# A change to a kernel

A Trainium2 kernel in raw Bass. Each change is traced through the code before it is run; then its result is given, and at the end why.

## The inputs

From the reference program:

~~~python
kernel_name = 'mk_hybrid_d1_jaxref_r4_de6e15'
~~~

The reference program's inputs, by name, type and shape:

~~~text
L0_attn_a_x: float32 [8, 512, 256]
L0_attn_a_ln1_g: float32 [256]
L0_attn_a_ln1_b: float32 [256]
L0_attn_a_ln2_g: float32 [256]
L0_attn_a_ln2_b: float32 [256]
L0_attn_a_rms_w: float32 [256]
L0_attn_a_in_proj_w: float32 [256, 512]
L0_attn_a_conv_w: float32 [256, 4]
L0_attn_a_conv_b: float32 [256]
L0_attn_a_x_proj_w: float32 [256, 96]
L0_attn_a_dt_proj_w: float32 [64, 256]
L0_attn_a_dt_proj_b: float32 [256]
L0_attn_a_A_log: float32 [256, 16]
L0_attn_a_D_param: float32 [256]
L0_attn_a_out_proj_w: float32 [256, 256]
L0_attn_a_ffn_w1: float32 [256, 1024]
L0_attn_a_ffn_b1: float32 [1024]
L0_attn_a_ffn_w2: float32 [1024, 256]
L0_attn_a_ffn_b2: float32 [256]
L0_attn_b_w_att_val: float32 [16, 16, 16]
L0_attn_b_wv_w: float32 [256, 256]
L0_attn_b_wv_b: float32 [256]
L0_attn_b_out_w: float32 [256, 256]
L0_attn_b_out_b: float32 [256]
L0_ffn_wf: float32 [256, 256]
L0_ffn_uf: float32 [256, 256]
L0_ffn_bf: float32 [256]
L0_ffn_wi: float32 [256, 256]
L0_ffn_ui: float32 [256, 256]
L0_ffn_bi: float32 [256]
L0_ffn_wc: float32 [256, 256]
L0_ffn_uc: float32 [256, 256]
L0_ffn_bc: float32 [256]
L0_ffn_wo: float32 [256, 256]
L0_ffn_uo: float32 [256, 256]
L0_ffn_bo: float32 [256]
L0_ffn_in_c: float32 [256]
~~~

## The kernel

This version passes the check below. Parts that the changes do not touch are left out, as marked.

~~~python
import numpy as np
import concourse.bass as bass
from concourse import mybir
from contextlib import ExitStack
F32 = mybir.dt.float32
BF16 = mybir.dt.bfloat16
ALU = mybir.AluOpType
ACT = mybir.ActivationFunctionType
AXIS = mybir.AxisListType
P = 128
D = 256
NB, L = 8, 512
NT = L // P
NF = D // P
NS = 16
SG = 4
EB = P // SG
NJ = D // EB
TAPS = 4
RANK = 64
HID = 4 * D
NH, HD = 16, 16
HU = NH // 2
VW = 32
EPS = 1e-5
VEC = {}
# ... lines 27 to 29 left out
NVEC = sum(w for _, w in VEC.values())
ROWS = ["ln1_g", "ln1_b", "ffn_b2", "bo"]
ATT_ROWS = ["wv_b", "out_b"]
OPS = {
# ... lines 34 to 41 left out
def marks(after):
    for mark in after:
        if isinstance(mark, list):
            yield from marks(mark)
        elif mark is not None:
            yield mark
def op(name, *operands, **modes):
    return name, operands, modes
def size(ap):
    return int(np.prod(ap.shape[1:]))
# ... lines 52 to 67 left out
    def __init__(self, queue, issues, after, sem, by):
        self.queue, self.issues, self.after, self.sem, self.by = queue, issues, after, sem, by
    def start(self):
        return max([self.queue.free] + [Queue.due.get(m, 0.0) for m in marks(self.after)])
# ... lines 72 to 96 left out
    def __init__(self, sem, slow=1.0, least=0.0):
        self.sem, self.count, self.passed, self.steps, self.least = sem, 0, {}, [], least
        self.free, self.slow = 0.0, slow
    def waits(self, after):
        need = {}
        for mark in marks(after):
            s, v = mark
            if v > self.passed.get(s, 0):
                need[s] = max(need.get(s, 0), v)
        return list(need.items())
    def do(self, issue, *after):
        return Step(self, [issue], after, self, 1)
    def quiet(self, issue, *after):
        return Step(self, [issue], after, None, 0)
    def group(self, issues, *after):
        return Step(self, issues, after, self, 1)
    def emit(self, eng):
        for need, issue, sem, by in self.steps:
            for s, v in need:
                eng.wait_ge(s, v)
            name, operands, modes = issue
            ins = OPS[name](eng)(*operands, **modes)
            if sem is not None:
                ins.then_inc(sem, by)
class Arrival:
    issued, free = 0.0, 0.0
    def __init__(self, sem):
        self.sem, self.count = sem, 0
    def load(self, queue, out, in_, *after):
        return Step(queue, [op("dma_start", out, in_)], after, self, 16)
class Ring:
    def __init__(self, items):
        self.items = [(x, None) for x in items]
    def take(self):
        return self.items.pop(0)
    def give(self, item, *marks):
        self.items.append((item, list(marks)))
WAIT = "wait"
def grab(ring):
    while not ring.items:
        yield WAIT
    return ring.take()
def until(there):
    while not there():
        yield WAIT
class Stream:
    def __init__(self, steps):
        self.steps, self.step, self.over, self.handicap = steps, WAIT, False, 0.0
    def go(self, mark=None):
        try:
            self.step = self.steps.send(mark)
        except StopIteration:
            self.over = True
# ... lines 150 to 168 left out
def build(nc, t_in, out):
    ctx = ExitStack()
    with ctx:
        sem = lambda name: ctx.enter_context(nc.semaphore(name))
        Queue.due, Arrival.issued, Arrival.free = {}, 0.0, 0.0
        pe, act, dve, sp = (Queue(sem(n)) for n in ("pe_done", "act_done", "dve_done", "sp_done"))
        pool = Queue(sem("pool_done"), 2.05, 950.0)
        arrive = lambda name: Arrival(sem(name))
        ARENA = 53180
        arena = ctx.enter_context(nc.sbuf_tensor("arena", [P, ARENA], F32))
# ... lines 179 to 193 left out
        psum = ctx.enter_context(nc.psum_tensor("psum", [P, 8, L], F32))
        bank = lambda i: psum[:, i, :]
        dram = lambda name, shape, dt: nc.dram_tensor(name, shape, dt, kind="Internal").ap()
# ... lines 197 to 199 left out
        part_dram = [dram(f"parts{i}", (2, 3, D, L), BF16) for i in range(2)]
# ... lines 201 to 220 left out
        row = lambda name: rows[:, ROWS.index(name), :]
        over_tiles = lambda r: r.unsqueeze(1).to_broadcast([P, NT, D])
# ... lines 223 to 232 left out
        xc = [sb(NF, L) for _ in range(2)]
# ... lines 234 to 243 left out
        dd_out = sb(NF, 2, L)
        NSLOT = 6
        ddb = sb(NSLOT, 2, L)
        bcb = [sb(2, 2, L) for _ in range(2)]
# ... lines 248 to 254 left out
        on = sb(NT, HU * HD)
# ... lines 256 to 267 left out
        cuo = sb(NT, D)
        x2 = [sb(NT, D) for _ in range(3)]
        x_ring = Ring([sb(NT * D) for _ in range(4)])
        tmp2 = Ring([sb(NT * D) for _ in range(3)])
# ... lines 272 to 274 left out
        parts = [sb(3, NF, L, dt=BF16) for _ in range(2)]
# ... lines 276 to 278 left out
        tok = lambda v: v.rearrange("p (t d) -> p t d", t=NT)
        feat = lambda v: v.rearrange("p (f t) -> p f t", f=NF)
        load = w_small.load
# ... lines 282 to 286 left out
        small_ready = load(sp, rows, t_in["rows"].partition_broadcast(P)).now()
# ... lines 288 to 306 left out
        def start_state(*after):
            z = pool.do(op("memset", c_state, 0.0), *after).now()
            for f in range(NF):
                z = pool.do(op("tensor_scalar", c_state[:, f, :], c_state[:, f, :], col("in_c", f), None, ALU.add), z, small_ready).now()
            return z
        def normalise(src, dst, ready, which, free=None):
            st, m, r = stats[which], mv[which], rstd[which]
            for t in range(NT):
                a = yield dve.do(op("bn_stats", st[:, t, :], src[:, t, :]), ready)
            for t in range(NT):
                b_ = yield dve.do(op("bn_aggr", m[:, t, :], st[:, t, :]), a)
            c = yield dve.do(op("tensor_scalar", r.unsqueeze(2), m[:, :, 1:2], EPS, None, ALU.add), b_)
            c = yield pool.do(op("tensor_tensor", r, r, neg_half, ALU.pow), c, minus_half)
            for t in range(NT):
                d_ = yield dve.do(op("tensor_scalar", dst[:, t, :], src[:, t, :], m[:, t, 0:1], r[:, t:t + 1],
                                                           ALU.subtract, ALU.mult), c, free)
            return d_
        def turn(src, f, ready, to, free):
            return pe.group([op("transpose", to[:, t * P:(t + 1) * P], src[:, t, f * P:(f + 1) * P], ident)
                             for t in range(NT)], ready, free, small_ready)
        def product(outs, *after):
            for o, terms in outs:
                for k, (l, r) in enumerate(terms):
                    issue = op("matmul", o, l, r, start=k == 0, stop=k == len(terms) - 1)
                    done = yield (pe.do if k == len(terms) - 1 else pe.quiet)(issue, *after)
            return done
        def halves(v):
            return v.rearrange("p (u d) -> p u d", u=2)
        def token_halves():
            return [slice(0, 2), slice(2, 4)]
        def token_product(ps, tiles, lhsT, rhs, *after):
            return product([(halves(ps)[:, t - tiles.start, :], [(lhsT[:, k, t * P:(t + 1) * P], rhs[:, k, :]) for k in range(NF)])
                            for t in range(tiles.start, tiles.stop)], *after)
        def gate_step(b, x_new, ready, x_give, banks, tmp, state, xwo_arrive, xwo_out):
# ... lines 341 to 360 left out
            for g, (fn, sc) in [(1, (ACT.Tanh, 0.5)), (2, (ACT.Tanh, 1.0)), (0, (ACT.Tanh, 0.5))]:
                gt, free = yield from grab(tmp)
                for f in range(NF):
                    ps, ps_free = yield from grab(banks)
                    w = slice(g * D + f * P, g * D + (f + 1) * P)
                    mm = yield from product([(ps, [(wx[:, k, w], feat(xrT)[:, k, :]) for k in range(NF)]
                                              + [(uh[:, k, w], c_state[:, k, :]) for k in range(NF)])],
                                            xrT_done, ps_free, gate_ready, state["c"])
                    bias = half_bias[:, 2 * g + f:2 * g + f + 1] if g < 2 else col("bc", f)
                    done = yield act.do(op("activation", feat(gt)[:, f, :], ps, fn, bias=bias, scale=sc), mm, free, made_bias)
                    banks.give(ps, done)
                gates.append((gt, done))
                if g == 2:
                    (gi, i_ok), (gc, c_ok) = gates
                    d_ = yield dve.do(op("scalar_tensor_tensor", feat(gi), feat(gi), 1.0, feat(gc), ALU.add, ALU.mult), i_ok, c_ok)
                    tmp.give(gc, d_)
            tmp.give(xrT, mm)
            gf, f_ok = gates[2]
            a = yield dve.do(op("scalar_tensor_tensor", feat(gf), feat(gf), 1.0, c_state, ALU.add, ALU.mult), f_ok, state["c"])
            s = yield dve.do(op("tensor_tensor", gf, gf, gi, ALU.add), a, d_)
            state["c"] = yield dve.do(op("tensor_scalar", c_state, feat(gf), 0.5, None, ALU.mult), s, mm)
            for gt in (gf, gi):
                tmp.give(gt, state["c"])
        y_banks = [bank(0), bank(1)]
        banks1 = Ring([bank(i) for i in range(2, 8)])
        zeros = pool.do(op("memset", c_state, 0.0)).now()
        cleared = [act.do(op("activation", x, c_state[:, 0, :], ACT.Copy), zeros).now() for x, _ in banks1.items]
        banks1.items = [(x, [m]) for (x, _), m in zip(banks1.items, cleared)]
        state = {"c": start_state(cleared), "sent": []}
        bc_sent, bc_in = [arrive(f"bc_out{i}") for i in range(2)], [arrive(f"bc_in{i}") for i in range(2)]
        dd_sent, dd_in = arrive("dd_out"), [arrive(f"dd_in{i}") for i in range(NSLOT)]
        x_sent = [arrive(f"x_sent{i}") for i in range(2)]
        xwo_sent = [arrive(f"xwo_sent{i}") for i in range(2)]
        S = {"xc": {}, "sz": {}, "xh": {}, "xb2": {}, "dd": {}, "bc": {}, "y_free": [None] * NF, "scans": 0, "yT": {}, "du": {}, "fed": [], "scanned": [], "z": {}, "xi": {}, "convs": 0, "dd_read": {},
             "bc_read": {}, "xi_free": None, "dbc_free": None, "dd_out_free": None, "xc_free": [None, None],
             "sz_free": [None, None], "xh_free": [None, None], "ddb_free": [None] * NSLOT, "bcb_free": [None, None],
             "x_sent": {}, "bc_src": {}, "dd_src": {}, "bcb_freed": [-1, -1],
             "dd_loads": 0, "dd_used": 0, "backs": 0, "back_loads": 0, "outs": 0, "x_back_free": None, "xh_read": {}, "xh_back_free": None, "gates": 0}
        xh_sent = [arrive(f"xh_sent{i}") for i in range(4)]
        back_in = arrive("back_in")
        def back_loads():
            for b in range(NB):
                yield from until(lambda: b in S["xh"] and S["backs"] == b)
                yield back_in.load(sp, x_back, t_in["x"][b].rearrange("(t p) d -> p t d", p=P), S["x_back_free"])
                S["x_back"] = yield back_in.load(sp, xh_back, xh_dram[b % 4].rearrange("t p d -> p t d"), S["xh"][b], S["xh_back_free"])
                S["xh_read"][b] = S["x_back"]
                S["back_loads"] = b + 1
        def x_fetches():
            for b in range(1, NB):
                yield from until(lambda: b - 1 in S["xh"])
                x_loads[b] = yield load_x(b, S["xh"][b - 1])
        def mamba_front(b):
            i = b % 2
            yield from until(lambda: b in x_loads)
            x_ok = x_loads[b]
            xn_ok = yield from normalise(x_front, x_front, x_ok, 0)
            h, f2 = yield from grab(tmp)
            h0_ok = yield from normalise(x_front, tok(h), xn_ok, 0, f2)
            hg_ok = yield pool.do(op("tensor_tensor", tok(h), tok(h), over_tiles(row("ln1_g")), ALU.mult), h0_ok, small_ready)
            h_ok = yield pool.do(op("tensor_tensor", tok(h), tok(h), over_tiles(row("ln1_b")), ALU.add), hg_ok)
            xh_ok = yield pool.do(op("tensor_tensor", x_front, x_front, tok(h), ALU.add), h_ok)
            S["xh"][b] = yield xh_sent[b % 4].load(sp, xh_dram[b % 4].rearrange("t p d -> p t d"), x_front, xh_ok, S["xh_read"].get(b - 4))
            mT, f3 = yield from grab(tmp)
            for t in range(NT):
                q = yield dve.do(op("tensor_tensor_reduce", out=tok(mT)[:, t, :], in0=tok(h)[:, t, :], in1=tok(h)[:, t, :],
                                    scale=1.0, scalar=0.0, op0=ALU.mult, op1=ALU.add,
                                    accum_out=rstd[0][:, t:t + 1]), h_ok, f3)
            q = yield dve.do(op("tensor_scalar", rstd[0], rstd[0], 1.0 / D, EPS, ALU.mult, ALU.add), q)
            q = yield pool.do(op("tensor_tensor", rstd[0], rstd[0], neg_half, ALU.pow), q)
            for t in range(NT):
                m_ok = yield dve.do(op("tensor_scalar", tok(h)[:, t, :], tok(h)[:, t, :], rstd[0][:, t:t + 1], None, ALU.mult),
                                    q, xh_ok)
            for f in range(NF):
                ps, pf = yield from grab(banks1)
                turned = yield turn(tok(h), f, m_ok, ps, pf)
                mT_ok = yield act.do(op("activation", feat(mT)[:, f, :], ps, ACT.Copy, scale=col("rms_w", f)), turned, q)
                banks1.give(ps, mT_ok)
            tmp.give(h, turned)
            for part in range(2):
                if part == 0:
                    yield from until(lambda: S["convs"] >= b)
                else:
                    yield from until(lambda: S["outs"] >= b - 1)
                for f in range(NF):
                    ps, pf = yield from grab(banks1)
                    mm = yield from product([(ps, [(w_in[:, k, part * D + f * P:part * D + (f + 1) * P], feat(mT)[:, k, :])
                                                   for k in range(NF)])], mT_ok, pf, mamba_ready)
                    if part == 0:
                        xi_ok = ok = yield act.do(op("activation", xi_pad[:, f, TAPS - 1:], ps, ACT.Copy), mm, S["xi_free"], zero_pad)
                    else:
                        z_ok = ok = yield act.do(op("activation", sz[i][:, f, :], ps, ACT.Copy, scale=0.5), mm, S["sz_free"][i])
                    banks1.give(ps, ok)
            tmp.give(mT, mm)
            S["z"][b], S["xi"][b] = z_ok, xi_ok
        def mamba_middle(b):
# ... lines 456 to 458 left out
            for f in range(NF):
                w = lambda k, f=f: conv_half[:, f * TAPS + k:f * TAPS + k + 1]
                c_ok = yield dve.do(op("tensor_scalar", feat(cv)[:, f, :], xi_pad[:, f, TAPS - 1:], w(TAPS - 1),
                                                                  conv_half[:, 8 + f:9 + f], ALU.mult, ALU.add), xi_ok, fc, made_conv)
                for k in range(TAPS - 1):
                    c_ok = yield dve.do(op("scalar_tensor_tensor", feat(cv)[:, f, :], xi_pad[:, f, k:k + L], w(k),
                                                                                  feat(cv)[:, f, :], ALU.mult, ALU.add), c_ok)
            S["xi_free"] = c_ok
            S["convs"] = b + 1
            th, tz = dd_out[:, :, 0, :], dd_out[:, :, 1, :]
            th_ok = yield act.do(op("activation", th, feat(cv), ACT.Tanh), c_ok, S["dd_out_free"])
            tz_ok = yield act.do(op("activation", tz, sz[i], ACT.Tanh), z_ok, S["dd_out_free"])
            xc_ok = yield dve.do(op("scalar_tensor_tensor", xc[i], th, 1.0, feat(cv), ALU.add, ALU.mult), th_ok, S["xc_free"][i])
            tmp_middle.give(cv, xc_ok)
            S["sz"][b] = yield dve.do(op("scalar_tensor_tensor", sz[i], tz, 1.0, sz[i], ALU.add, ALU.mult), tz_ok)
            ps, pf = yield from grab(banks1)
            nr = RANK + 2 * NS
            mm = yield from product([(ps[0:nr, :], [(w_xp[:, k, :], xc[i][:, k, :]) for k in range(NF)])], xc_ok, pf)
            dbc_ok = yield act.do(op("activation", dbc[0:nr, :], ps[0:nr, :], ACT.Copy), mm, S["dbc_free"])
            banks1.give(ps, dbc_ok)
            sent = yield bc_sent[i].load(sp, bc_dram[i], dbc[RANK:nr, :], dbc_ok, S["bc_read"].get(b - 2))
            src = bc_dram[i].rearrange("(c s q g) t -> s q c g t", c=2, s=SG, q=2)
            S["bc_src"][b] = (src, sent)
            v, fv = yield from grab(tmp_middle)
            for f in range(NF):
                ps, pf = yield from grab(banks1)
                mm = yield from product([(ps, [(w_dt[0:RANK, f * P:(f + 1) * P], dbc[0:RANK, :])])], dbc_ok, pf)
                v_ok = yield act.do(op("activation", feat(v)[:, f, :], ps, ACT.Identity, bias=col("dt_b", f)), mm, fv)
                banks1.give(ps, v_ok)
            S["dbc_free"] = [mm, sent]
            u, fu = yield from grab(tmp_middle)
            ln, w_ = dd_out[:, :, 0, :], dd_out[:, :, 1, :]
            a_ok = yield dve.do(op("scalar_tensor_tensor", u, v, -1.0, v, ALU.mult, ALU.min), v_ok, fu)
            u_ok = yield act.do(op("activation", u, u, ACT.Exp), a_ok)
            w_ok = yield dve.do(op("tensor_scalar", w_, feat(u), 1.0, -1.0, ALU.add, ALU.add), u_ok, S["sz"][b])
            ln_ok = yield act.do(op("activation", ln, feat(u), ACT.Ln, bias=1.0), u_ok, xc_ok)
            r_ok = yield dve.do(op("tensor_tensor", w_, feat(u), w_, ALU.subtract), w_ok)
            s_ok = yield dve.do(op("tensor_tensor", ln, ln, w_, ALU.add), r_ok, ln_ok)
            d_ok = yield dve.do(op("scalar_tensor_tensor", ln, feat(v), 0.0, ln, ALU.max, ALU.add), s_ok)
            tmp_middle.give(u, r_ok, ln_ok)
            tmp_middle.give(v, d_ok)
            S["du"][b] = du_ok = yield pool.do(op("tensor_tensor", dd_out[:, :, 1, :], dd_out[:, :, 0, :], xc[i], ALU.mult), d_ok)
            sent = yield dd_sent.load(sp, dd_dram[i].rearrange("(f p) c t -> p f c t", p=P), dd_out, d_ok, du_ok, S["dd_read"].get(b - 2))
            S["dd_out_free"] = sent
            S["dd_src"][b] = sent
        def bc_spread():
            for b in range(NB):
                for q in range(2):
                    yield from until(lambda: b in S["bc_src"] and S["bcb_freed"][q] == b - 1)
                    src, sent = S["bc_src"][b]
                    for s in range(SG):
                        got = yield bc_in[q].load(sp, bcb[q][s * EB:(s + 1) * EB], src[s, q].partition_broadcast(EB), sent,
                                                  S["bcb_free"][q])
                    S["bc"][b, q] = got
                    S["bc_read"].setdefault(b, []).append(got)
        def dd_spread():
            for n in range(NB * NJ):
                b, j, place = n // NJ, n % NJ, n % NSLOT
                yield from until(lambda: n < S["dd_used"] + NSLOT and b in S["dd_src"])
                for s in range(SG):
                    got = yield dd_in[place].load(sp, ddb[s * EB:(s + 1) * EB, place, :, :],
                                                  dd_dram[b % 2][j * EB:(j + 1) * EB], S["dd_src"][b], S["ddb_free"][place])
                S["dd"][b, j] = got
                S["dd_read"].setdefault(b, []).append(got)
        def scan_feed(b):
            for f in range(NF):
                for q in range(2):
                    for jj in range(NJ // NF):
                        j = f * (NJ // NF) + jj
                        place = (b * NJ + j) % NSLOT
                        yield from until(lambda: (b, j) in S["dd"] and (b, q) in S["bc"])
                        hb, fh = yield from grab(hb_ring)
                        bx_ok = yield pool.do(op("tensor_tensor", hb, ddb[:, place, 1:2, :].to_broadcast([P, 2, L]),
                                                 bcb[q][:, 0, :, :], ALU.mult), S["dd"][b, j], S["bc"][b, q], fh)
                        dA, fa = yield from grab(dA_ring)
                        for g in range(2):
                            ai = j * SG + 2 * q + g
                            dA_ok = yield act.do(op("activation", dA[:, g, :], ddb[:, place, 0, :], ACT.Exp,
                                                    scale=A_neg[:, ai:ai + 1]), S["dd"][b, j], fa, made_A)
                        if q == 1:
                            S["ddb_free"][place] = [dA_ok, bx_ok]
                            S["dd_used"] += 1
                        S["fed"].append((dA, dA_ok, hb, bx_ok))
        def mamba_scan(b):
            i = b % 2
            for f in range(NF):
                for q in range(2):
                    held = []
                    for jj in range(NJ // NF):
                        yield from until(lambda: S["fed"])
                        dA, dA_ok, hb, bx_ok = S["fed"].pop(0)
                        for g in range(2):
                            h_ok = yield dve.do(op("tensor_tensor_scan", hb[:, g, :], dA[:, g, :], hb[:, g, :], 0.0,
                                                   ALU.mult, ALU.add), dA_ok, bx_ok)
                        dA_ring.give(dA, h_ok)
                        hc_ok = yield dve.do(op("tensor_tensor", hb, hb, bcb[q][:, 1, :, :], ALU.mult), h_ok)
                        held.append((hb, hc_ok))
                    if f == NF - 1:
                        S["bcb_free"][q], S["bcb_freed"][q] = hc_ok, b
                    S["scanned"].append((b, f, q, held))
        def mamba_sum(b):
            i = b % 2
            for f in range(NF):
                for q in range(2):
                    yield from until(lambda: S["scanned"])
                    _, _, _, held = S["scanned"].pop(0)
                    y_ok = yield pe.group([op("matmul", y_banks[f][jj * EB:(jj + 1) * EB, :], sel, hb[:, g, :],
                                              start=(q == 0 and g == 0), stop=(q == 1 and g == 1))
                                           for g in range(2) for jj, (hb, _) in enumerate(held)],
                                          [m for _, m in held], S["y_free"][f], small_ready)
                    for hb, _ in held:
                        hb_ring.give(hb, y_ok)
                a = yield dve.do(op("scalar_tensor_tensor", xc[i][:, f, :], xc[i][:, f, :], col("D", f), y_banks[f],
                                    ALU.mult, ALU.add), y_ok, S["du"][b])
                S["y_free"][f] = a
                S["yT"][b] = yield dve.do(op("tensor_tensor", xc[i][:, f, :], xc[i][:, f, :], sz[i][:, f, :], ALU.mult), a)
            S["sz_free"][i] = S["yT"][b]
            S["scans"] = b + 1
        def mamba_back(b):
# ... lines 578 to 580 left out
            for tiles in token_halves():
                ps, pf = yield from grab(banks1)
                mm = yield from token_product(ps, tiles, xc[i], w_out, S["yT"][b], pf)
                x1_ok = yield dve.do(op("tensor_tensor", xh_back[:, tiles, :], halves(ps), xh_back[:, tiles, :], ALU.add), mm, loaded)
                banks1.give(ps, x1_ok)
            S["xc_free"][i] = mm
            S["outs"] = b + 1
            h2, f2 = yield from grab(tmp_back)
            h2_ok = yield from normalise(xh_back, tok(h2), x1_ok, 1, f2)
            xb2_ok = yield pool.do(op("tensor_tensor", x_back, x_back, over_tiles(row("ffn_b2")), ALU.add), loaded)
            s_ok = yield pool.do(op("tensor_tensor", x_back, x_back, xh_back, ALU.add), x1_ok, xb2_ok)
            S["xh_back_free"] = [s_ok, h2_ok]
            hT, f3 = yield from grab(tmp_back)
            for f in range(NF):
                ps, pf = yield from grab(banks1)
                turned = yield turn(tok(h2), f, h2_ok, ps, pf)
                hT_ok = yield act.do(op("activation", feat(hT)[:, f, :], ps, ACT.Identity, scale=col("ln2_g", f),
                                        bias=col("ln2_b", f)), turned, f3)
# ... lines 599 to 603 left out
            nh = HID // P
            r, fr = yield from grab(tmp_back)
            r_free = [fr, fr]
            def second(c, r_ok):
                for t in range(NT):
                    done = yield (pe.do if t == NT - 1 else pe.quiet)(
                        op("matmul", halves(acc[t // 2][0])[:, t % 2, :], feat(r)[:, c % 2, t * P:(t + 1) * P], w2[:, c, :],
                           start=(c == 0 and t % 2 == 0), stop=(c == nh - 1), skip_group_check=True), r_ok, acc[0][1], acc[1][1])
                r_free[c % 2] = done
# ... lines 613 to 624 left out
            for tiles, (ps, _) in zip(token_halves(), acc):
                x_ok = yield dve.do(op("tensor_tensor", x_back[:, tiles, :], halves(ps), x_back[:, tiles, :], ALU.add), mm2, s_ok)
                banks1.give(ps, x_ok)
            sent = yield x_sent[i].load(sp, x_dram[0][b].rearrange("t p d -> p t d"), x_back, x_ok)
            S["x_sent"][b] = sent
            S["x_new"] = x_ok
        def fronts():
            for b in range(NB):
                yield from mamba_front(b)
        def middles():
            for b in range(NB):
                yield from until(lambda: b in S["z"])
                yield from mamba_middle(b)
        def feeds():
            for b in range(NB):
                yield from scan_feed(b)
        def scans():
            for b in range(NB):
                yield from mamba_scan(b)
        def sums():
            for b in range(NB):
                yield from mamba_sum(b)
        def backs():
            for b in range(NB):
                yield from until(lambda: S["scans"] > b)
                yield from mamba_back(b)
                yield from until(lambda: S["backs"] > b)
        def gates():
            for b in range(NB):
                yield from until(lambda: b in S["x_sent"])
                def give(mark):
                    S["backs"], S["x_back_free"] = b + 1, [mark, S["x_sent"][b]]
                yield from gate_step(b, x_back, S["x_new"], give, banks1, tmp_gate, state, xwo_sent, xwo_dram[0])
                S["gates"] = b + 1
        def final_state(banks, *after):
            for tiles in token_halves():
                ps, pf = yield from grab(banks)
                mm = yield from token_product(ps, tiles, c_state, uo, state["c"], pf)
                done = yield dve.do(op("tensor_tensor", cuo[:, tiles, :], halves(ps),
                                       row("bo").unsqueeze(1).to_broadcast([P, 2, D]), ALU.add), mm, *after)
                banks.give(ps, done)
            state["cuo"], state["c_read"] = done, mm
        def first_final_state():
            yield from until(lambda: S["gates"] == NB and early)
            yield from final_state(banks1, early)
        qk_rows = {"q": [0, 0, 1, 1, 0, 2], "k": [0, 1, 0, 1, 2, 0]}
        nrow = 6 * HD
        NU = 2 * NB
        x2_in, xwo_in = [arrive(f"x2_in{i}") for i in range(2)], [arrive(f"xwo_in{i}") for i in range(2)]
        part_sent = [arrive(f"part_sent{i}") for i in range(2)]
        qk_in = [arrive(f"qk_in{i}") for i in range(3)]
        nm_sent, nm_in = arrive("max_sent"), [arrive(f"max_in{i}") for i in range(3)]
        x3_sent = [arrive(f"x3_sent{i}") for i in range(2)]
        xwo2_sent = [arrive(f"xwo2_sent{i}") for i in range(2)]
        first_sent = state["sent"]
        early = []
        everything = []
        T = {"x2": {}, "x2_free": [early] * 3, "parts_free": [early, early], "v": {}, "v_free": [early] * 2,
             "qk_free": [early] * 3, "qk": {}, "part": {}, "part_read": {}, "nm": {}, "nm_free": everything,
             "nm_read": {}, "ot_free": [everything] * 2, "on_free": everything, "oT_free": everything, "mx_free": [everything] * 2,
             "x3": {}, "x_sent": {}, "rden_free": everything, "x_loaded": {}, "ready": {}, "out_loaded": {},
             "v_used": 0, "scored": [], "shifted": [], "weights": [], "ots": [], "exps": 0, "gates": 0, "ends": 0}
        def counts(queues, arrivals):
            return [(x.sem, x.count) for x in queues] + [(a.sem, a.count) for a in arrivals]
        def prepare():
            yield from until(lambda: S["scans"] == NB)
            early.extend(counts([act, dve, pool, pe], [*x_in, *xh_sent, dd_sent, *dd_in, *bc_sent, *bc_in]))
            T["y_banks"] = list(early)
            yield w_att.load(sp, w_v, kn(t_in["w_v"]), early)
            yield w_att.load(sp, att_rows, t_in["att_rows"].partition_broadcast(P), early)
            yield w_att.load(sp, w_o, kn(t_in["w_o"]), early)
            T["ready"]["w"] = yield w_att.load(sp, w_q, t_in["w_q"].rearrange("p (f m) -> p f m", f=NF), early)
            for i in range(2):
                v_set = yield pool.do(op("memset", v_sb[i], 0.0), early)
                T["ready"]["v"] = yield pool.do(op("memset", v_sb[i][:, :, :, HD:HD + 1], 1.0), v_set)
            for i in range(3):
                T["ready"]["ones"] = yield dve.do(op("memset", kp[i][nrow:nrow + 3], 1.0), early)
        def x2_fetches(first, last):
            yield from until(lambda: early)
            for b in range(first, last):
                xs, fs = yield from grab(x_ring)
                xw, fw = yield from grab(x_ring)
                xs_ok = yield x2_in[b % 2].load(sp, tok(xs), x_dram[0][b].rearrange("t p d -> p t d"), fs, early, S["x_sent"][b])
                xw_ok = yield xwo_in[b % 2].load(sp, tok(xw), xwo_dram[0][b].rearrange("t p d -> p t d"), fw, early, first_sent[b])
                T["x_loaded"][b] = xs, xs_ok, xw, xw_ok
        weave(fronts(), backs(), dd_spread(), gates(), feeds(), scans(), sums(), middles(),
              x2_fetches(0, 2), first_final_state(), bc_spread(), x_fetches(), back_loads(), prepare())
        everything.extend(counts([act, dve, pool, pe], [*x_sent, *xwo_sent]))
        state["sent"] = []
        cuo_ok = state["cuo"]
        att_ready, v_set, k_ones = T["ready"]["w"], T["ready"]["v"], T["ready"]["ones"]
        max_banks, st_banks, pv_banks, banks2 = (Ring([]) for _ in range(4))
        max_banks.items = [(x, T["y_banks"]) for x in y_banks]
        banks2.items, st_banks.items, pv_banks.items = banks1.items[0:3], banks1.items[3:5], banks1.items[5:6]
        p_ring.items = [(x, everything) for x, _ in p_ring.items]
        tmp2.items = [(x, early) for x, _ in tmp2.items]
        tmp3.items = [(x, everything) for x, _ in tmp3.items]
        def second_start():
            z = yield pool.do(op("memset", c_state, 0.0), state["c_read"])
            for f in range(NF):
                z = yield pool.do(op("tensor_scalar", c_state[:, f, :], c_state[:, f, :], col("in_c", f), None, ALU.add), z)
            state["c"], T["started"] = z, True
        def attend_front(b):
            i, i3 = b % 2, b % 3
            yield from until(lambda: b in T["x_loaded"])
            xs, xs_ok, xw, xw_ok = T["x_loaded"][b]
            a = yield pool.do(op("tensor_tensor", tok(xw), tok(xw), cuo, ALU.add), xw_ok, cuo_ok)
            a = yield act.do(op("activation", xw, xw, ACT.Tanh), a)
            x2_ok = yield pool.do(op("tensor_tensor", x2[i3], tok(xs), tok(xw), ALU.add), a, xs_ok, T["x2_free"][i3])
            x_ring.give(xs, x2_ok)
            x_ring.give(xw, x2_ok)
            xa, fa = yield from grab(tmp2)
            xa_ok = yield from normalise(x2[i3], tok(xa), x2_ok, 0, fa)
            T["x2"][b] = yield pool.do(op("tensor_tensor", x2[i3], x2[i3], over_tiles(att_rows[:, 1, :]), ALU.add), xa_ok, att_ready)
            xaT, fx = yield from grab(tmp2)
            for f in range(NF):
                ps, pf = yield from grab(banks2)
                turned = yield turn(tok(xa), f, xa_ok, ps, pf)
                k_ok = yield dve.do(op("tensor_copy", feat(xaT)[:, f, :], ps), turned, fx)
                banks2.give(ps, k_ok)
            tmp2.give(xa, turned)
            q, fq = yield from grab(tmp2)
            for f in range(NF):
                ps, pf = yield from grab(banks2)
                mm = yield from product([(ps, [(w_q[:, f, :], feat(xaT)[:, f, :])])], k_ok, pf, att_ready)
                q_ok = yield act.do(op("activation", feat(q)[:, f, :], ps, ACT.Copy), mm, fq)
                banks2.give(ps, q_ok)
            for tiles in token_halves():
                ps, pf = yield from grab(banks2)
                mm = yield from token_product(ps, tiles, feat(xaT), w_v, k_ok, pf)
                for t in range(tiles.start, tiles.stop):
                    v_ok = yield dve.do(op("tensor_tensor", v_sb[i][:, t, :, 0:HD],
                                           halves(ps)[:, t - tiles.start, :].rearrange("p (h e) -> p h e", e=HD),
                                           att_rows[:, 0, :].rearrange("p (h e) -> p h e", e=HD), ALU.add),
                                        mm, att_ready, v_set, T["v_free"][i])
                banks2.give(ps, v_ok)
            T["v"][b] = v_ok
            for n, (src, ok) in enumerate([(q, q_ok), (xaT, k_ok)]):
                pt = parts[n]
                r, fr = yield from grab(tmp2)
                a = yield dve.do(op("tensor_copy", pt[:, 0, :, :], feat(src)), ok, T["parts_free"][n])
                a = yield pool.do(op("tensor_tensor", feat(r), feat(src), pt[:, 0, :, :], ALU.subtract), a, fr)
                a = yield dve.do(op("tensor_copy", pt[:, 1, :, :], feat(r)), a)
                a = yield pool.do(op("tensor_tensor", pt[:, 2, :, :], feat(r), pt[:, 1, :, :], ALU.subtract), a)
                tmp2.give(r, a)
                tmp2.give(src, a, mm)
                sent = None
                for c in range(3):
                    sent = yield part_sent[i].load(sp, part_dram[i][n, c].rearrange("(f p) t -> p f t", p=P), pt[:, c], a, T["part_read"].get(b - 2))
                T["parts_free"][n] = sent
            T["part"][b] = sent
        def fetches():
            for u in range(NU):
                yield from until(lambda: u // 2 in T["part"] and u < T["exps"] + 3)
                b, f, s = u // 2, u % 2, u % 3
                for n, (name, dst) in enumerate([("q", qp[s]), ("k", kp[s])]):
                    for r, c in enumerate(qk_rows[name]):
                        got = yield qk_in[s].load(sp, dst[r * HD:(r + 1) * HD],
                                                  part_dram[b % 2][n, c, f * P:(f + 1) * P, :].rearrange("(h e) t -> e h t", e=HD),
                                                  T["part"][b], T["qk_free"][s])
                T["qk"][u] = got
                if f == 1:
                    T["part_read"][b] = [T["qk"][u - 1], got]
        def attend_scores(u):
            s = u % 3
            for h in range(HU):
                for t in range(NT):
                    ps, pf = yield from grab(max_banks)
                    mm = yield from product([(ps, [(qp[s][0:nrow, h, t * P:(t + 1) * P], kp[s][0:nrow, h, :])])], T["qk"][u], pf)
                    T["scored"].append((ps, mm))
        def attend_max(u):
            s, m = u % 3, mx[u % 2]
            for n in range(HU * NT):
                yield from until(lambda: T["scored"])
                ps, mm = T["scored"].pop(0)
                m_ok = yield dve.do(op("tensor_reduce", m[:, n:n + 1], ps, AXIS.X, ALU.max), mm, T["mx_free"][u % 2])
                max_banks.give(ps, m_ok)
            ps, pf = yield from grab(max_banks)
            n = HU * NT
            turned = yield pe.do(op("transpose", ps[0:n, 0:P], m, ident), m_ok, pf)
            T["mx_free"][u % 2] = turned
            a = yield dve.do(op("tensor_scalar", nm[0:n, :], ps[0:n, 0:P], -1.0, None, ALU.mult), turned, T["nm_free"])
            max_banks.give(ps, a)
            for c in range(3):
                a = yield dve.do(op("tensor_copy", nm_parts[0:n, c, :], nm[0:n, :]), a, T["nm_free"])
                if c < 2:
                    a = yield dve.do(op("tensor_tensor", nm[0:n, :], nm[0:n, :], nm_parts[0:n, c, :], ALU.subtract), a)
            sent = yield nm_sent.load(sp, max_dram[u % 2].rearrange("c r t -> r c t"), nm_parts[0:n], a, T["nm_read"].get(u - 2))
            T["nm_free"] = sent
            T["nm"][u] = yield nm_in[s].load(sp, qp[s][nrow:nrow + 3, :, :], max_dram[u % 2].rearrange("c (h r) t -> c h (r t)", h=HU), sent)
            T["nm_read"][u] = T["nm"][u]
        def attend_exp(u):
            s = u % 3
            for q in range(2):
                for kt in range(NT):
                    held = []
                    for h in range(q * 4, q * 4 + 4):
                        st, sf = yield from grab(st_banks)
                        mm = yield from product([(st, [(kp[s][0:nrow + 3, h, kt * P:(kt + 1) * P], qp[s][0:nrow + 3, h, :])])],
                                                T["nm"][u], T["qk"][u], k_ones, sf)
                        T["shifted"].append((st, mm))
            T["qk_free"][s] = mm
            T["exps"] = u + 1
        def attend_exp2(u):
            for n in range(2 * NT):
                held = []
                for _ in range(4):
                    yield from until(lambda: T["shifted"])
                    st, mm = T["shifted"].pop(0)
                    pt, pf = yield from grab(p_ring)
                    p_ok = yield act.do(op("activation", pt, st, ACT.Exp, scale=HD ** -0.5), mm, pf)
                    st_banks.give(st, p_ok)
                    held.append((pt, p_ok))
                T["weights"].append(held)
# ... lines 839 to 857 left out
        def attend_end(u):
# ... lines 859 to 861 left out
            for tiles in token_halves():
# ... lines 863 to 868 left out
                for t in range(tiles.start, tiles.stop):
                    on_ok = yield dve.do(op("tensor_tensor", on[:, t, :].rearrange("p (h e) -> p h e", e=HD),
                                            p5[:, t - tiles.start, :, 0:HD],
                                            rden[:, t, :].unsqueeze(2).to_broadcast([P, HU, HD]), ALU.mult), r_ok, T["on_free"])
                banks2.give(ps, on_ok)
            T["ot_free"][u % 2] = turned
# ... lines 875 to 877 left out
            T["on_free"] = turned
            oT_ok = yield act.do(op("activation", oT[:, f, :], ps, ACT.Copy), turned, T["oT_free"] if f == 0 else None)
            banks2.give(ps, oT_ok)
            if f == 0:
                T["oT_half"] = oT_ok
                return
            i3 = b % 3
            for tiles in token_halves():
                ps, pf = yield from grab(banks2)
                mm = yield from token_product(ps, tiles, oT, w_o, oT_ok, T["oT_half"], pf)
                x3_ok = yield dve.do(op("tensor_tensor", x2[i3][:, tiles, :], halves(ps), x2[i3][:, tiles, :], ALU.add), mm, T["x2"][b])
                banks2.give(ps, x3_ok)
            T["oT_free"] = mm
            T["x3"][b] = x3_ok
            T["x_sent"][b] = yield x3_sent[b % 2].load(sp, x_dram[1][b].rearrange("t p d -> p t d"), x2[i3], x3_ok)
        def second_gate(b):
            def give(mark):
                T["x2_free"][b % 3] = [mark, T["x_sent"][b]]
            yield from gate_step(b, x2[b % 3], T["x3"][b], give, banks2, tmp3, state, xwo2_sent, xwo_dram[1])
        def attend_fronts():
            for b in range(NB):
                yield from until(lambda: T["v_used"] >= b - 1 and T["gates"] >= b - 2)
                yield from attend_front(b)
        def attend_all_scores():
            for u in range(NU):
                yield from until(lambda: u in T["qk"])
                yield from attend_scores(u)
        def attend_maxes():
            for u in range(NU):
                yield from attend_max(u)
        def attend_exps():
            for u in range(NU):
                yield from until(lambda: u in T["nm"])
                yield from attend_exp(u)
        def attend_exps2():
            for u in range(NU):
                yield from attend_exp2(u)
        def attend_all_values():
            for u in range(NU):
                yield from until(lambda: T["ends"] >= u - 1)
                yield from attend_values(u)
        def attend_ends():
            for u in range(NU):
                yield from until(lambda: T["ots"])
                yield from attend_end(u)
                T["ends"] = u + 1
        def second_gates():
            for b in range(NB):
                yield from until(lambda: b in T["x3"] and "started" in T)
                yield from second_gate(b)
                T["gates"] = b + 1
        out_sent = [arrive(f"out_sent{i}") for i in range(2)]
        out_in = [arrive(f"out_in{i}") for i in range(NB)]
        def out_fetches():
            yield from until(lambda: T["ends"] == NU)
            over = counts([act, dve, pool, pe], [*part_sent, *qk_in, *nm_in])
            for b in range(NB):
                yield from until(lambda: len(state["sent"]) > b)
                yield out_in[b].load(sp, out_x[b], x_dram[1][b].rearrange("t p d -> p t d"), over, T["x_sent"][b])
                T["out_loaded"][b] = yield out_in[b].load(sp, out_xwo[b], xwo_dram[1][b].rearrange("t p d -> p t d"), over,
                                                          state["sent"][b])
        def out_step(b):
            loaded = T["out_loaded"][b]
            a = yield (pool if b % 3 == 2 else dve).do(op("tensor_tensor", out_xwo[b], out_xwo[b], cuo, ALU.add), loaded, state["cuo"])
            a = yield act.do(op("activation", out_xwo[b], out_xwo[b], ACT.Tanh), a)
            a = yield dve.do(op("tensor_tensor", out_x[b], out_x[b], out_xwo[b], ALU.add), a)
            yield out_sent[b % 2].load(sp, out[b].rearrange("(t p) d -> p t d", p=P), out_x[b], a)
# ... lines 945 to 947 left out
        weave(*(out_step(b) for b in range(NB)))
        finals = [(a.sem, a.count) for a in [*out_sent, *xh_sent, *x_sent, *xwo_sent, dd_sent, *bc_sent, *x3_sent, *xwo2_sent, nm_sent, *part_sent]]
        block = ctx.enter_context(nc.Block())
        @block.sync
        def _(e):
            sp.emit(e)
            for s, v in sp.waits(finals):
                e.wait_ge(s, v)
        @block.scalar
        def _(e):
            act.emit(e)
        @block.vector
        def _(e):
            dve.emit(e)
        @block.gpsimd
        def _(e):
            pool.emit(e)
        @block.tensor
        def _(e):
            pe.emit(e)
def kernel(**inputs):
# ... lines 969 to 986 left out
    sel = np.tile(np.eye(EB, dtype=np.float32), (SG, 1))
# ... lines 988 to 997 left out
    for name, v in arrays.items():
        feed[f"{name}_dram"] = np.ascontiguousarray(v)
        t_in[name] = nc.dram_tensor(f"{name}_dram", v.shape, F32, kind="ExternalInput").ap()
    out = nc.dram_tensor("out_dram", (NB, L, D), F32, kind="ExternalOutput").ap()
# ... lines 1002 to 1005 left out
~~~

## The check

Each version is built for the chip and then run in the instruction-level simulator with its race detector on. The run must end, and the outputs must be finite and agree with the reference within bounds. A version can fail by a data race, a semaphore race, a deadlock, NaN or inf, wrong values, a read of memory that it has not written, or a refusal by the build. The simulator fills memory that was never written with NaN and refuses most reads of bytes that still belong to an earlier tile.

## Change 1, to the kernel above

~~~diff
--- before.py
+++ after.py
@@ -416,8 +416,9 @@
             xn_ok = yield from normalise(x_front, x_front, x_ok, 0)
             h, f2 = yield from grab(tmp)
             h0_ok = yield from normalise(x_front, tok(h), xn_ok, 0, f2)
-            hg_ok = yield pool.do(op("tensor_tensor", tok(h), tok(h), over_tiles(row("ln1_g")), ALU.mult), h0_ok, small_ready)
-            h_ok = yield pool.do(op("tensor_tensor", tok(h), tok(h), over_tiles(row("ln1_b")), ALU.add), hg_ok)
+            front_engine = dve if b == 0 else pool
+            hg_ok = yield front_engine.do(op("tensor_tensor", tok(h), tok(h), over_tiles(row("ln1_g")), ALU.mult), h0_ok, small_ready)
+            h_ok = yield front_engine.do(op("tensor_tensor", tok(h), tok(h), over_tiles(row("ln1_b")), ALU.add), hg_ok)
             xh_ok = yield pool.do(op("tensor_tensor", x_front, x_front, tok(h), ALU.add), h_ok)
             S["xh"][b] = yield xh_sent[b % 4].load(sp, xh_dram[b % 4].rearrange("t p d -> p t d"), x_front, xh_ok, S["xh_read"].get(b - 4))
             mT, f3 = yield from grab(tmp)
@@ -497,7 +498,7 @@
             d_ok = yield dve.do(op("scalar_tensor_tensor", ln, feat(v), 0.0, ln, ALU.max, ALU.add), s_ok)
             tmp_middle.give(u, r_ok, ln_ok)
             tmp_middle.give(v, d_ok)
-            S["du"][b] = du_ok = yield pool.do(op("tensor_tensor", dd_out[:, :, 1, :], dd_out[:, :, 0, :], xc[i], ALU.mult), d_ok)
+            S["du"][b] = du_ok = yield (dve if b == 0 else pool).do(op("tensor_tensor", dd_out[:, :, 1, :], dd_out[:, :, 0, :], xc[i], ALU.mult), d_ok)
             sent = yield dd_sent.load(sp, dd_dram[i].rearrange("(f p) c t -> p f c t", p=P), dd_out, d_ok, du_ok, S["dd_read"].get(b - 2))
             S["dd_out_free"] = sent
             S["dd_src"][b] = sent
@@ -551,10 +552,11 @@
                             h_ok = yield dve.do(op("tensor_tensor_scan", hb[:, g, :], dA[:, g, :], hb[:, g, :], 0.0,
                                                    ALU.mult, ALU.add), dA_ok, bx_ok)
                         dA_ring.give(dA, h_ok)
-                        hc_ok = yield dve.do(op("tensor_tensor", hb, hb, bcb[q][:, 1, :, :], ALU.mult), h_ok)
+                        hc_ok = yield (pool if jj == 0 and q == 1 else dve).do(
+                            op("tensor_tensor", hb, hb, bcb[q][:, 1, :, :], ALU.mult), h_ok)
                         held.append((hb, hc_ok))
                     if f == NF - 1:
-                        S["bcb_free"][q], S["bcb_freed"][q] = hc_ok, b
+                        S["bcb_free"][q], S["bcb_freed"][q] = [m for _, m in held], b
                     S["scanned"].append((b, f, q, held))
         def mamba_sum(b):
             i = b % 2
@@ -671,7 +673,7 @@
         nrow = 6 * HD
         NU = 2 * NB
         x2_in, xwo_in = [arrive(f"x2_in{i}") for i in range(2)], [arrive(f"xwo_in{i}") for i in range(2)]
-        part_sent = [arrive(f"part_sent{i}") for i in range(2)]
+        part_sent = [arrive(f"part_sent{i}") for i in range(4)]
         qk_in = [arrive(f"qk_in{i}") for i in range(3)]
         nm_sent, nm_in = arrive("max_sent"), [arrive(f"max_in{i}") for i in range(3)]
         x3_sent = [arrive(f"x3_sent{i}") for i in range(2)]
@@ -726,11 +728,12 @@
             state["c"], T["started"] = z, True
         def attend_front(b):
             i, i3 = b % 2, b % 3
+            front_engine = dve if b == 0 else pool
             yield from until(lambda: b in T["x_loaded"])
             xs, xs_ok, xw, xw_ok = T["x_loaded"][b]
-            a = yield pool.do(op("tensor_tensor", tok(xw), tok(xw), cuo, ALU.add), xw_ok, cuo_ok)
+            a = yield front_engine.do(op("tensor_tensor", tok(xw), tok(xw), cuo, ALU.add), xw_ok, cuo_ok)
             a = yield act.do(op("activation", xw, xw, ACT.Tanh), a)
-            x2_ok = yield pool.do(op("tensor_tensor", x2[i3], tok(xs), tok(xw), ALU.add), a, xs_ok, T["x2_free"][i3])
+            x2_ok = yield front_engine.do(op("tensor_tensor", x2[i3], tok(xs), tok(xw), ALU.add), a, xs_ok, T["x2_free"][i3])
             x_ring.give(xs, x2_ok)
             x_ring.give(xw, x2_ok)
             xa, fa = yield from grab(tmp2)
@@ -749,6 +752,21 @@
                 mm = yield from product([(ps, [(w_q[:, f, :], feat(xaT)[:, f, :])])], k_ok, pf, att_ready)
                 q_ok = yield act.do(op("activation", feat(q)[:, f, :], ps, ACT.Copy), mm, fq)
                 banks2.give(ps, q_ok)
+            for n, src, ok in [(1, xaT, k_ok), (0, q, q_ok)]:
+                pt = parts[n]
+                def send(c, ok):
+                    return part_sent[2 * n + i].load(sp, part_dram[i][n, c].rearrange("(f p) t -> p f t", p=P), pt[:, c], ok, T["part_read"].get(b - 2))
+                r, fr = yield from grab(tmp2)
+                a = yield dve.do(op("tensor_copy", pt[:, 0, :, :], feat(src)), ok, T["parts_free"][n])
+                yield send(0, a)
+                a = yield front_engine.do(op("tensor_tensor", feat(r), feat(src), pt[:, 0, :, :], ALU.subtract), a, fr)
+                a = yield dve.do(op("tensor_copy", pt[:, 1, :, :], feat(r)), a)
+                yield send(1, a)
+                a = yield front_engine.do(op("tensor_tensor", pt[:, 2, :, :], feat(r), pt[:, 1, :, :], ALU.subtract), a)
+                T["parts_free"][n] = yield send(2, a)
+                tmp2.give(r, a)
+            tmp2.give(q, a)
+            T["part"][b] = list(T["parts_free"])
             for tiles in token_halves():
                 ps, pf = yield from grab(banks2)
                 mm = yield from token_product(ps, tiles, feat(xaT), w_v, k_ok, pf)
@@ -759,20 +777,7 @@
                                         mm, att_ready, v_set, T["v_free"][i])
                 banks2.give(ps, v_ok)
             T["v"][b] = v_ok
-            for n, (src, ok) in enumerate([(q, q_ok), (xaT, k_ok)]):
-                pt = parts[n]
-                r, fr = yield from grab(tmp2)
-                a = yield dve.do(op("tensor_copy", pt[:, 0, :, :], feat(src)), ok, T["parts_free"][n])
-                a = yield pool.do(op("tensor_tensor", feat(r), feat(src), pt[:, 0, :, :], ALU.subtract), a, fr)
-                a = yield dve.do(op("tensor_copy", pt[:, 1, :, :], feat(r)), a)
-                a = yield pool.do(op("tensor_tensor", pt[:, 2, :, :], feat(r), pt[:, 1, :, :], ALU.subtract), a)
-                tmp2.give(r, a)
-                tmp2.give(src, a, mm)
-                sent = None
-                for c in range(3):
-                    sent = yield part_sent[i].load(sp, part_dram[i][n, c].rearrange("(f p) t -> p f t", p=P), pt[:, c], a, T["part_read"].get(b - 2))
-                T["parts_free"][n] = sent
-            T["part"][b] = sent
+            tmp2.give(xaT, a, mm)
         def fetches():
             for u in range(NU):
                 yield from until(lambda: u // 2 in T["part"] and u < T["exps"] + 3)
@@ -905,6 +910,7 @@
         def attend_maxes():
             for u in range(NU):
                 yield from attend_max(u)
+            st_banks.items += max_banks.items
         def attend_exps():
             for u in range(NU):
                 yield from until(lambda: u in T["nm"])
~~~

### Trace

1. The hunks in order.
 - mamba_front: the two `ln1` operations on `tok(h)` go to `dve` when b == 0.
 - mamba_middle: the `du` product into `dd_out[:, :, 1, :]` goes to `dve` when b == 0.
 - mamba_scan: the multiply by `bcb[q][:, 1]` goes to `pool` when jj == 0 and q == 1; `bcb_free[q]` becomes a list of the marks in `held`.
 - `part_sent` grows from 2 to 4 semaphores.
 - attend_front: four operations change engine for b == 0. The split into `parts` moves ahead of the v product, goes k first, and sends each part as it is made, on `part_sent[2 * n + i]`. `T["part"][b]` becomes a list of two marks.
 - attend_maxes: at its end `st_banks.items += max_banks.items`.

2. Mamba_front on VectorE. `hg_ok` waits for `h0_ok` and `small_ready`; `h_ok` waits for `hg_ok`; the pool add waits for `h_ok`. The mark of a compute step is the pair (semaphore, count) of the queue that ran the step, so the engine change carries through. All operands are F32 in SBUF on 128 partitions. These close.

3. The `du` product. It waits for `d_ok`, which follows `s_ok`, `r_ok` and `ln_ok`, so `w_` is no longer needed. The load into `dd_dram` waits for `du_ok`. mamba_sum overwrites `xc[i]` after `S["du"][b]`. For b == 0 that is a DVE mark, still waited on. `tmp_middle.give(u, r_ok, ln_ok)` is unaffected.

4. The scan on pool. NJ = 256/32 = 8, so NJ // NF = 4 and jj runs 0..3. For q = 1, jj = 0 the multiply waits only for `h_ok`, a DVE count. It reads `hb`, written by the scan, and `bcb[1][:, 1]`, written by DMA. Is the DMA ordered before the pool read? `bx_ok` was a pool operation that itself waited for `S["bc"][b, q]` on the pool queue, and `h_ok` waits for `bx_ok`. That orders it.

5. Who frees `hb` and `bcb`? `held` carries each mark and the matmul group waits for `[m for _, m in held]`, so the pool mark is included. `hb_ring.give(hb, y_ok)` follows the matmuls. For `bcb`, the last writer's next load waits for all four marks of `held` at f = 1; the f = 0 pool read came earlier on the same pool queue than the f = 1 one, and its mark was also waited for by the PE group. The old code kept only the last `hc_ok`, which would have missed the pool read; the list repairs it. The earlier reads of `bcb[q][:, 0]` by `bx_ok` precede `h_ok`. `marks` flattens lists, so a list is an accepted mark.

6. Can pool deadlock? Steps are appended in the order weave picks, and a mark exists only after its step was issued. A wait therefore always names an earlier-issued step, so the emitted queues hold no cycle. A Stream that cannot advance yields WAIT. The pool step depends on `h_ok` already issued. No cycle arises here.

7. `early` collects counts of act, dve, pool and pe once `S["scans"] == NB`. By then every mamba_sum was issued, and the pool multiplies with it. `y_banks` and the arena reuse are covered.

8. `part_sent` semaphores. Two more semaphores; the total is around 80 by the printed names. `counts(... [*part_sent, *qk_in, *nm_in])` and `finals` both spread the list, so four are covered.

9. Is one semaphore shared by DMAs in flight? `part_sent[2n+i]` takes three loads for batch b: +48. `T["parts_free"][n]` is the mark of the third, value 48 for b = 0. The waits name only the full count 48, met only when all three have landed. Batch b + 2 adds 48 more; could its increments come before the wait for 48 is passed? Those loads wait for `T["part_read"].get(b - 2)`, the qk loads, which waited for `T["part"][b-2]`. `part_read` must exist when batch b is traced: attend_fronts waits for `T["v_used"] >= b - 1`, so values of batch b − 2 have been issued, and their scores needed `qk`, which sets `part_read`. The old form relied on the same chain, with q and k of one batch sharing a semaphore. Is any wait for an intermediate value made? `send(0)` and `send(1)` return marks that are dropped. None is waited for.

10. The parts buffers. `pt[:, 0]` is rewritten by the first `tensor_copy` after `T["parts_free"][n]`, all three sends of the previous batch complete. `pt[:, 1]` and `pt[:, 2]` are written later in the chain: the second copy waits for `a`, after the first copy, on engines whose chain includes that wait. `pt[:, 2]` is written by `front_engine` after `a` from DVE, which had passed `parts_free`. Each send waits for the mark of its own write: `send(0, a)` the copy, `send(1, a)` the second copy, `send(2, a)` the subtraction. `send` closes over n and pt and is called inside the same iteration.

11. Initial `T["parts_free"]` is `[early, early]`; `list(T["parts_free"])` is taken after both have been replaced by marks. It is a copy, so batch b + 1 does not alter it.

12. tmp2 has three slots. At the loop: xa was given after the transposes, xaT and q are held, so `r` takes the third. It is given at the end of n = 1 and taken again for n = 0, with `fr` = the final subtraction. Then `tmp2.give(q, a)`: q's readers are the first copy and the subtraction into `r`, both before `a`. `tmp2.give(xaT, a, mm)`: is `a` the right mark for xaT? It is the n = 0 final mark. xaT's readers in the n = 1 pass were the DVE copy and the `front_engine` subtraction. The n = 0 chain is later on the same `front_engine` queue, and its subtraction waits on `fr`, the n = 1 final mark, which followed xaT's subtraction. `mm` after the v product covers the last v matmul; earlier PE reads, the q products included, precede it in order on PE. That holds. `fr` may arrive as a list; `marks` handles it.

13. b == 0 on DVE in attend_front: `cuo_ok` and `xw_ok` are waited on; `x2_ok` waits `a`, `xs_ok`, `x2_free`. The bf16 `pt` writes on DVE are of SBUF; two inputs of mixed dtype ran in pool form already, and DVE takes any dtype with FP32 compute. All inputs start at partition 0 presumably, being 128 rows high, so no quadrant mismatch.

14. Bank donation. After the last attend_max, `max_banks.items` are two (x, marks) pairs added to `st_banks`. attend_max gives a bank back after the `m_ok` or `a` reader, and the transpose bank is given too. Both rings then share tuples, but does anything grab `max_banks` later? attend_scores for u = 15 had to be issued first, and all 32 of its products are consumed before attend_max(15) ends; nothing grabs it afterwards. Are both banks in the list then? Every scored bank was popped and given. So two items, whole banks 0 and 1, with their marks passed as `sf`. `grab` pops from `self.items`, and `+=` extends the same list. Consumers use the full [P, L] st; size matches.

15. Weighing. Left-out lines of gate_step and attend_end do not decide any changed access. The riskiest new access is the pool read of `bcb[1]` and `hb` in the scan, closed by `[m for _, m in held]` on both the free mark and the matmul group. The next is the release of xaT, closed by `fr` on the n = 0 subtraction. No fault stands, and the forecast is that the version passes.

Verdict before the run: it passes the check (chance of passing: 87 in 100).

### Result

The version passed the check.

## Why change 1 passed

A near version failed with a semaphore race:

~~~text
SemaphoreRace: DVE (I-5391) waits for semaphore $136 part_sent0 >= 48, which can be met by SP (I-686) (incremented it to 16), SP (I-688) (incremented it to 32), SP (I-690) (incremented it to 48) and also by SP (I-692) (incremented it to 64), SP (I-694) (incremented it to 80), SP (I-696) (incremented it to 96): on hardware the wait may pass after either.
~~~

From that version to this one:

~~~diff
--- before.py
+++ after.py
@@ -553,8 +553,9 @@
                                                    ALU.mult, ALU.add), dA_ok, bx_ok)
                         dA_ring.give(dA, h_ok)
-                        hc_ok = yield (pool if jj == 0 and q == 0 and f == 0 else dve).do(op("tensor_tensor", hb, hb, bcb[q][:, 1, :, :], ALU.mult), h_ok)
+                        hc_ok = yield (pool if jj == 0 and q == 1 else dve).do(
+                            op("tensor_tensor", hb, hb, bcb[q][:, 1, :, :], ALU.mult), h_ok)
                         held.append((hb, hc_ok))
                     if f == NF - 1:
-                        S["bcb_free"][q], S["bcb_freed"][q] = hc_ok, b
+                        S["bcb_free"][q], S["bcb_freed"][q] = [m for _, m in held], b
                     S["scanned"].append((b, f, q, held))
         def mamba_sum(b):
@@ -673,5 +674,5 @@
         NU = 2 * NB
         x2_in, xwo_in = [arrive(f"x2_in{i}") for i in range(2)], [arrive(f"xwo_in{i}") for i in range(2)]
-        part_sent = [arrive(f"part_sent{i}") for i in range(2)]
+        part_sent = [arrive(f"part_sent{i}") for i in range(4)]
         qk_in = [arrive(f"qk_in{i}") for i in range(3)]
         nm_sent, nm_in = arrive("max_sent"), [arrive(f"max_in{i}") for i in range(3)]
@@ -755,5 +756,5 @@
                 pt = parts[n]
                 def send(c, ok):
-                    return part_sent[i].load(sp, part_dram[i][n, c].rearrange("(f p) t -> p f t", p=P), pt[:, c], ok, T["part_read"].get(b - 2))
+                    return part_sent[2 * n + i].load(sp, part_dram[i][n, c].rearrange("(f p) t -> p f t", p=P), pt[:, c], ok, T["part_read"].get(b - 2))
                 r, fr = yield from grab(tmp2)
                 a = yield dve.do(op("tensor_copy", pt[:, 0, :, :], feat(src)), ok, T["parts_free"][n])
@@ -766,5 +767,5 @@
                 tmp2.give(r, a)
             tmp2.give(q, a)
-            T["part"][b] = T["parts_free"][0]
+            T["part"][b] = list(T["parts_free"])
             for tiles in token_halves():
                 ps, pf = yield from grab(banks2)
~~~

The riskiest spot is a DMA semaphore whose intermediate total is waited on while other loads raise it. In this change `part_sent[2 * n + i]` gives each tensor and batch parity its own semaphore. For batch 0 the three k sends raise one to 48 and the three q sends raise another to 48.

In batch 1 the DVE copy into `pt[:, 0, :, :]` waits for `T["parts_free"][n]`, which is 48 there. Only those three loads can meet it. The next loads on that semaphore belong to batch 2 and wait for its copy, which DVE runs after the batch 1 copy that held the wait, so they cannot come early.

The near version used `part_sent[i]`. Its k sends made 16, 32 and 48, and its q sends 64, 80 and 96 on the same semaphore, and nothing ordered the q sends after the DVE wait or after the landing of the k sends that it counted. This is the message: `part_sent0 >= 48`, met by I-686, I-688, I-690 or by I-692, I-694, I-696. The rule comes from the message; the Trainium skill's DMA page gives the cause, since loads in flight on one semaphore can fill each other's count.

With two semaphores, one mark's count no longer counts both tensors' sends, hence `list(T["parts_free"])`, which names both counts.

The kernel before also shared `part_sent[i]`. Why its wait for 48 was accepted is not shown in print; likely the woven order, which is left out.

On a chip. No chip run of this version is shown, and a pass in the simulator leaves that open.

The trace in hindsight. The forecast was right. Step 9 decided it: it asked about one semaphore shared by loads in flight, and found three loads per semaphore and only full counts waited on.

One number is false: step 8's "around 80" semaphores by the printed names. The printed `sem` and `arrive` calls make 54, and those in left-out lines come on top. Step 9's chain through `T["part_read"]` orders batch 2's sends after the sends that the DVE wait for 48 counted, which is enough to close that wait; batch 1's copy standing before batch 2's on DVE closes it as well.

Step 9 leaned on `T["v_used"]` from the left-out attend_values, and its remark that the old form relied on the same chain is a guess. Step 6 leaned on weave and now; "presumably" in step 13 is a guess.

The pass settles, for the checker, the doubts on the pool multiply, the release of xaT and the donated banks.

To carry over. When a change reorders or splits DMA sends, list for every waited total which loads can raise that semaphore, and find what orders each later load after the wait or after the loads that the wait counted. If nothing does either, the total may be met ambiguously.
